# Split gate/up weight pieces kept in a DRAM scratch after the first token block and reloaded by DMA for later blocks

A Trainium2 kernel in raw Bass, reviewed for correctness before it was run.

## The reference

~~~python
import numpy as np
import jax
import jax.numpy as jnp
def _softmax(x, axis=-1):
    return jax.nn.softmax(x, axis=axis)
def _gelu(x):
    return jax.nn.gelu(x, approximate=True)
def _silu(x):
    return jax.nn.silu(x)
def _sigmoid(x):
    return jax.nn.sigmoid(x)
def _layernorm(x, axis=-1, eps=1e-05):
    m = jnp.mean(x, axis=axis, keepdims=True)
    v = jnp.var(x, axis=axis, keepdims=True)
    return (x - m) / jnp.sqrt(v + eps)
def _scatter_add(tgt, idx, src, axis=0):
    return tgt.at[idx].add(src)
def _segment_sum(src, seg, n):
    return jax.ops.segment_sum(src, seg, n)
kernel_name = 'mk_seq_postln_d1_jaxref_r4_a90ee1'
def setup_inputs(seed: int=0):
    np.random.seed(seed)
    _w = jnp.asarray
    def _L0_attn_setup():
        import jax, jax.numpy as jnp
        import numpy as np
        B, S, DM = (2, 512, 512)
        H, KVH, HD = (16, 4, 128)
        REP = H // KVH
        ROPE_BASE = 10000.0
        EPS = 1e-06
        def _rope_tables(seq_len, dim):
            inv_freq = 1.0 / ROPE_BASE ** (jnp.arange(0, dim, 2, dtype=jnp.float32) / dim)
            t = jnp.arange(seq_len, dtype=jnp.float32)
            freqs = jnp.outer(t, inv_freq)
            emb = jnp.concatenate([freqs, freqs], -1)
            return (jnp.cos(emb), jnp.sin(emb))
        def _rotate_half(x):
            d = x.shape[-1] // 2
            return jnp.concatenate([-x[..., d:], x[..., :d]], axis=-1)
        key = jax.random.key(seed)
        k0, k1, k2, k3, k4 = jax.random.split(key, 5)
        w = lambda k, o, i: jax.random.normal(k, (o, i), jnp.float32) * (1.0 / np.sqrt(i))
        return {'x': jax.random.normal(k0, (B, S, DM), jnp.float32), 'Wq': w(k1, H * HD, DM), 'Wk': w(k2, KVH * HD, DM), 'Wv': w(k3, KVH * HD, DM), 'Wo': w(k4, DM, H * HD)}
    _L0_attn_in = _L0_attn_setup()
    def _L0_ffn_setup():
        import jax, jax.numpy as jnp
        import numpy as np
        HIDDEN = 512
        INTER = 2048
        SCALE = 64.0
        def fwht(x):
            orig_shape = x.shape
            n = orig_shape[-1]
            x = x.reshape(-1, n)
            h = 1
            while h < n:
                x = x.reshape(-1, n // (2 * h), 2, h)
                a, b = (x[:, :, 0, :], x[:, :, 1, :])
                x = jnp.stack([a + b, a - b], axis=2).reshape(-1, n)
                h *= 2
            return (x / jnp.sqrt(jnp.asarray(n, x.dtype))).reshape(orig_shape)
        key = jax.random.key(seed)
        ks = jax.random.split(key, 8)
        inp = jax.random.normal(ks[0], (4, 512, HIDDEN), dtype=jnp.float32)
        SU_ug = jnp.where(jax.random.bernoulli(ks[1], 0.5, (HIDDEN,)), 1.0, -1.0).astype(jnp.float32)
        SU_dp = jnp.where(jax.random.bernoulli(ks[2], 0.5, (INTER,)), 1.0, -1.0).astype(jnp.float32)
        Wscale_ug = jax.random.uniform(ks[3], (2 * INTER,), jnp.float32, 0.5, 1.5)
        Wscale_dp = jax.random.uniform(ks[4], (HIDDEN,), jnp.float32, 0.5, 1.5)
        W_up = jax.random.normal(ks[5], (INTER, HIDDEN), dtype=jnp.float32) * 0.02
        W_gate = jax.random.normal(ks[6], (INTER, HIDDEN), dtype=jnp.float32) * 0.02
        W_down = jax.random.normal(ks[7], (HIDDEN, INTER), dtype=jnp.float32) * 0.02
        return {'input': inp, 'SU_ug': SU_ug, 'SU_dp': SU_dp, 'Wscale_ug': Wscale_ug, 'Wscale_dp': Wscale_dp, 'W_up': W_up, 'W_gate': W_gate, 'W_down': W_down}
    _L0_ffn_in = _L0_ffn_setup()
    _d = {'L0_attn_x': _L0_attn_in['x'], 'L0_attn_Wq': _L0_attn_in['Wq'], 'L0_attn_Wk': _L0_attn_in['Wk'], 'L0_attn_Wv': _L0_attn_in['Wv'], 'L0_attn_Wo': _L0_attn_in['Wo'], 'L0_ffn_SU_ug': _L0_ffn_in['SU_ug'], 'L0_ffn_SU_dp': _L0_ffn_in['SU_dp'], 'L0_ffn_Wscale_ug': _L0_ffn_in['Wscale_ug'], 'L0_ffn_Wscale_dp': _L0_ffn_in['Wscale_dp'], 'L0_ffn_W_up': _L0_ffn_in['W_up'], 'L0_ffn_W_gate': _L0_ffn_in['W_gate'], 'L0_ffn_W_down': _L0_ffn_in['W_down']}
    _x0 = _d['L0_attn_x']
    _d['L0_attn_x'] = jax.random.normal(jax.random.fold_in(jax.random.key(seed), 1), (1, 4096, 512), dtype=_x0.dtype)
    del _x0
    return _d
def reference(L0_attn_x, L0_attn_Wq, L0_attn_Wk, L0_attn_Wv, L0_attn_Wo, L0_ffn_SU_ug, L0_ffn_SU_dp, L0_ffn_Wscale_ug, L0_ffn_Wscale_dp, L0_ffn_W_up, L0_ffn_W_gate, L0_ffn_W_down):
    def _L0_attn_ref(x, Wq, Wk, Wv, Wo):
        import jax, jax.numpy as jnp
        import numpy as np
        B, S, DM = (2, 512, 512)
        H, KVH, HD = (16, 4, 128)
        REP = H // KVH
        ROPE_BASE = 10000.0
        EPS = 1e-06
        def _rope_tables(seq_len, dim):
            inv_freq = 1.0 / ROPE_BASE ** (jnp.arange(0, dim, 2, dtype=jnp.float32) / dim)
            t = jnp.arange(seq_len, dtype=jnp.float32)
            freqs = jnp.outer(t, inv_freq)
            emb = jnp.concatenate([freqs, freqs], -1)
            return (jnp.cos(emb), jnp.sin(emb))
        def _rotate_half(x):
            d = x.shape[-1] // 2
            return jnp.concatenate([-x[..., d:], x[..., :d]], axis=-1)
        bsz, seq_len, _ = x.shape
        q = (x @ Wq.T).reshape(bsz, seq_len, H, HD).transpose(0, 2, 1, 3)
        k = (x @ Wk.T).reshape(bsz, seq_len, KVH, HD).transpose(0, 2, 1, 3)
        v = (x @ Wv.T).reshape(bsz, seq_len, KVH, HD).transpose(0, 2, 1, 3)
        cos, sin = _rope_tables(seq_len, HD)
        cos, sin = (cos[None, None], sin[None, None])
        q = q * cos + _rotate_half(q) * sin
        k = k * cos + _rotate_half(k) * sin
        k = jnp.repeat(k, REP, axis=1)
        v = jnp.repeat(v, REP, axis=1)
        qf = jax.nn.elu(q) + 1.0
        kf = jax.nn.elu(k) + 1.0
        qf_t = qf.transpose(2, 0, 1, 3)
        kf_t = kf.transpose(2, 0, 1, 3)
        v_t = v.transpose(2, 0, 1, 3)
        def step(carry, inp):
            state, z = carry
            q_s, k_s, v_s = inp
            state = state + k_s[..., :, None] * v_s[..., None, :]
            z = z + k_s
            num = jnp.einsum('bhe,bhed->bhd', q_s, state)
            den = jnp.einsum('bhe,bhe->bh', q_s, z)[..., None] + EPS
            return ((state, z), num / den)
        init = (jnp.zeros((bsz, H, HD, HD), x.dtype), jnp.zeros((bsz, H, HD), x.dtype))
        _, out = jax.lax.scan(step, init, (qf_t, kf_t, v_t))
        out = out.transpose(1, 0, 2, 3).reshape(bsz, seq_len, H * HD)
        return out @ Wo.T
    def _L0_ffn_ref(input, SU_ug, SU_dp, Wscale_ug, Wscale_dp, W_up, W_gate, W_down):
        import jax, jax.numpy as jnp
        import numpy as np
        HIDDEN = 512
        INTER = 2048
        SCALE = 64.0
        def fwht(x):
            orig_shape = x.shape
            n = orig_shape[-1]
            x = x.reshape(-1, n)
            h = 1
            while h < n:
                x = x.reshape(-1, n // (2 * h), 2, h)
                a, b = (x[:, :, 0, :], x[:, :, 1, :])
                x = jnp.stack([a + b, a - b], axis=2).reshape(-1, n)
                h *= 2
            return (x / jnp.sqrt(jnp.asarray(n, x.dtype))).reshape(orig_shape)
        n = SU_ug.shape[0]
        x = input.reshape(-1, n)
        x = fwht(x * SU_ug) / SCALE
        x_up = x @ W_up.T * (Wscale_ug[:INTER] * SCALE)
        x_gate = x @ W_gate.T * (Wscale_ug[INTER:] * SCALE)
        x = jax.nn.silu(x_gate) * x_up
        x = fwht(x * SU_dp) / SCALE
        x = x @ W_down.T * (Wscale_dp * SCALE)
        return x.reshape(input.shape)
    x = L0_attn_x
    x = _layernorm(x + _L0_attn_ref(x, L0_attn_Wq, L0_attn_Wk, L0_attn_Wv, L0_attn_Wo), axis=-1)
    x = _layernorm(x + _L0_ffn_ref(x, L0_ffn_SU_ug, L0_ffn_SU_dp, L0_ffn_Wscale_ug, L0_ffn_Wscale_dp, L0_ffn_W_up, L0_ffn_W_gate, L0_ffn_W_down), axis=-1)
    return x
_drawn_inputs = setup_inputs
def setup_inputs(seed=0):
    import zlib
    import numpy as np
    out = dict(_drawn_inputs(seed))
    spreads = {}
    factors = {}
    for name, (base, spread) in spreads.items():
        noise = np.random.default_rng([zlib.crc32(name.encode()), seed]).standard_normal(out[name].shape)
        drawn = base * np.exp(spread * noise) if base else spread * noise
        out[name] = jnp.asarray(drawn.astype(out[name].dtype))
    for name, factor in factors.items():
        out[name] = (out[name] * factor).astype(out[name].dtype)
    return out
~~~

## The kernel before

This version passed the check below.

Parts that the change does not touch are left out, as marked.

~~~python
from contextlib import ExitStack
import numpy as np
import concourse.bass as bass
from concourse import mybir
F32 = mybir.dt.float32
F32R = mybir.dt.float32r
ALU = mybir.AluOpType
ACT = mybir.ActivationFunctionType
AX_X = mybir.AxisListType.X
P = 128
T = 4096
D = 512
DC = D // P
H, KV, HD = 16, 4, 128
G = H // KV
MT = 512
NM = T // MT
CH = 128
NCH = MT // CH
F = 2048
FB = F // P
EPS = 1e-5
BASE = 1152
ZEROINGS = 18
def f32(ap):
    return ap.bitcast(F32)
ORDER_PE = """
# ... lines 28 to 32 left out
ORDER_ACT = """
# ... lines 34 to 39 left out
ORDER_DVE = """
# ... lines 41 to 46 left out
ORDER_POOL = """
# ... lines 48 to 51 left out
ORDER_SP = """
# ... lines 53 to 56 left out
EVENTS = {"PE": events_in(ORDER_PE), "ACT": events_in(ORDER_ACT), "DVE": events_in(ORDER_DVE),
          "POOL": events_in(ORDER_POOL), "SP": events_in(ORDER_SP)}
START_PE = """
J00 J01 V0 V1 J02 V2 J03 V3 J04 J10 J11 T0 J12 C00 J13 C01 Z00 J14 U00 C02 Z01 J20 U01 C03 Z02 U02 Z03 D0 T1 C10
"""
START_ACT = """
# ... lines 63 to 66 left out
START_DVE = """
# ... lines 68 to 71 left out
START_POOL = """
I00 I01 L00 L01 I02 w09 L02 I03 w11 L03 I04 I10 L04 I11 L10 I12 G00 L11 I13 G01 L12 I14 L13 G02 L14 I20 G03
"""
START_SP = """
# ... lines 76 to 79 left out
START = {"PE": start_events(START_PE), "ACT": start_events(START_ACT), "DVE": start_events(START_DVE),
# ... lines 81 to 85 left out
FIRST_TILE = {"ACT": first_tile(ORDER_ACT, (("w17", "O02"), ("w18", "X20"), ("w19", "L20"), ("w20", "S22"), ("w21", "X23"), ("w22", "L23"), ("w23", "O11"))),
              "DVE": first_tile(ORDER_DVE, (("w17", "N10"), ("w18", "P12"), ("w19", "E21"), ("w20", "M23"), ("w21", "A12"), ("w22", "Y1"), ("w23", "P23"))),
              "POOL": first_tile(ORDER_POOL, ())}
POOL_PIECES = (9, 11)
NU = KV * NCH
NR = KV * (G + 1)
NT = G + 1
XS = 3
NW = H + KV + DC
NB = 3
JOBS = [e for e in EVENTS["PE"] if e[0] in "JVTD"]
def job_bank(kind, a, b=0):
    return [e[:3] for e in JOBS].index((kind, a, b)) % NB
START_JOBS = [e[:3] for e in START["PE"] if e[0] in "JVTD"]
START_ROUND = (job_bank("D", 0), job_bank("T", 1), job_bank("J", 2, 0), NB, NB + 1)
START_BANK = {job: START_ROUND[i % (NB + 2)] for i, job in enumerate(START_JOBS[:12])}
# ... lines 102 to 124 left out
LAST_PE = """
# ... lines 126 to 128 left out
LAST_DVE = """
N10 R20 A10 P12 E20 P13 M21 P14 R21 N11 A11 E21 Q2 M22 R22 M23 E22 R23 M24 E23 R24 N12 A12 P21 E24 A13 Y1 P22
M30 N13 P23 R30 P24 M31 A20 R31 E30 K2 E31 N20 A21 Q3 M32 R32 M33 N21 E32 R33 M34 A22 N22 R34 E33 Y2
A23 E34 N23 K3 N30 A30 A31 N31 P31 P32 A32 N32 N33 A33 P33 P34 Y3
"""
LAST_POOL = """
G10 I21 L20 G11 L21 I22 I23 I24 L22 L23 G12 L24 I30 G13 I31 G20 L30 G21 I32 L31 I33 I34 G22 L32 G23 L33 L34
G30 G31 G32 G33
"""
LAST_TILE = {"PE": events_in(LAST_PE), "DVE": events_in(LAST_DVE), "POOL": events_in(LAST_POOL)}
W_PARTS = ("g0", "g1", "u1", "S1", "S2", "S3", "S4")
X_PARTS = ("a0", "a1", "T2", "T1", "T3", "T4", "b1")
PRODUCTS = ("g0", "g1", "S2", "S1", "S3", "u1", "S4")
NP = len(PRODUCTS)
TWO = 2 * MT
NS2 = T // TWO
def phases(nc, xT, wq, wk, wv, cosT, sinT, x, wo, su, consts, wd, sd, wsd, wg, wu, wsg, wsu, num_d, den_d, rden_d, x1_d, x2_d, wd_d, out):
    ctx = ExitStack()
    NC = T // CH
    WP = 8
    QC = D // NM
    KB = DC // 2
    XR, HS, WDS = 2, 3, 3
    ZL = 5
    KZ = NS2 * 2 * FB - ZL
    with ctx:
        def sem(name):
            return ctx.enter_context(nc.semaphore(name))
        def at(kb, name, shape, dt=F32):
            return nc.alloc_sbuf_tensor_at(name, shape, dt, offset=int(BASE + 1024 * kb))
        wqh, wql = at(0, "wqh", [P, H, DC, HD], F32R), at(32, "wql", [P, H, DC, HD], F32R)
        wvh, wvl = at(88, "wvh", [P, DC, KV * HD], F32R), at(104, "wvl", [P, DC, KV * HD], F32R)
# ... lines 161 to 194 left out
        x_at = dict(zip(X_PARTS, ((124, 128), (140, 144), (22, 26), (30, 34), (38, 42), (46, 50), (54, 58))))
        xh = [at(x_at[n][0], f"xch{i}", [P, KB, MT], F32R) for i, n in enumerate(X_PARTS)]
        xl = [at(x_at[n][1], f"xcl{i}", [P, KB, MT], F32R) for i, n in enumerate(X_PARTS)]
        xq = at(104, "xcr", [P, 2, DC, MT])
        xt = [at(k, f"xct{i}", [P, KB, MT]) for i, k in enumerate((210, 214, 218, 176))]
        wh = [at(k, f"wch{i}", [P, NP, KB, P], F32R) for i, k in enumerate((96, 4))]
        wl = [at(k, f"wcl{i}", [P, NP, KB, P], F32R) for i, k in enumerate((64, 11))]
        wr = [at(k, f"wcr{i}", [P, 2, DC, P]) for i, k in enumerate((88, 84))]
        ws = at(92, "wcs", [P, 4, KB, P])
        wdr = [at(k, f"wdr{i}", [P, D]) for i, k in enumerate((0, 2, 154))]
        wdh, wdl = [at(72 + 4 * i, f"wdh{i}", [P, D], F32R) for i in range(2)], [at(74 + 4 * i, f"wdl{i}", [P, D], F32R) for i in range(2)]
        hb = [at(200 + 2 * f if f < 4 else 18 + 2 * (f - 4) if f < 6 else 180 + 2 * (f - 6), f"hb{f}", [P, MT])
# ... lines 207 to 209 left out
        tha, thb = at(138, "tha", [P, MT]), at(152, "thb", [P, MT])
        hh = [at(k, f"hh{i}", [P, MT], F32R) for i, k in enumerate((120, 156, 80))]
        hl = [at(k + 2, f"hl{i}", [P, MT], F32R) for i, k in enumerate((120, 156, 80))]
        wdz = [at(22 + 2 * i, f"wdz{i}", [P, D], F32R) for i in range(2 * ZL)]
# ... lines 214 to 224 left out
        pj = [ctx.enter_context(nc.psum_tensor(f"pj{i}", [P, MT], F32)) for i in range(NB)]
        psc = [ctx.enter_context(nc.psum_tensor(f"psc{i}", [P, G * CH], F32)) for i in range(2)]
        pnum = [ctx.enter_context(nc.psum_tensor(f"pnum{i}", [P, G * CH], F32)) for i in range(2)]
        pst = ctx.enter_context(nc.psum_tensor("pst", [P, KV * HD], F32))
        jobs_at = pj + pnum
        free = sorted(range(NB), key=lambda i: max(k for k, e in enumerate(JOBS) if not e[3] and job_bank(*e[:3]) == i))
        banks = [pj[free[0]], psc[0], psc[1], pj[free[1]], pj[free[2]], pnum[0], pnum[1], pst]
        py, pt, ph = [banks[0], banks[3]], [banks[i][:, :].rearrange("p (c t) -> p c t", c=DC) for i in (2, 1)], banks[4:]
        banks = [banks[:4], banks[4:]]
        x_v = x.rearrange("(n p) d -> n p d", p=CH)
        x1_v = x1_d.rearrange("(n p) d -> n p d", p=CH)
        out_v = out.rearrange("(n p) d -> n p d", p=CH)
        wa_in = [sem(f"wa_in{i}") for i in range(NW)]
# ... lines 238 to 265 left out
        o_done, o_hi, o_lo = sem("o_done"), sem("o_hi"), sem("o_lo")
        y_done = sem("y_done")
        r_done = sem("r_done")
        ln_step, rstd_done, x1_ready = sem("ln_step"), sem("rstd_done"), sem("x1_ready")
        x1_out = [sem("x1_out0"), sem("x1_out1")]
        tr_done = sem("tr_done")
        tr_free = sem("tr_free")
        bf_step, xs_hi = sem("bf_step"), sem("xs_hi")
        xs_lo = sem("xs_lo")
        had_done = sem("had_done")
        had_free = sem("had_free")
        x2_out = sem("x2_out")
        f_in, sc_in, sd_ready = sem("f_in"), sem("sc_in"), sem("sd_ready")
        f_step, f_hi, f_lo, f_mm, f_w, f_out = sem("f_step"), sem("f_hi"), sem("f_lo"), sem("f_mm"), sem("f_w"), sem("f_out")
        w_in, wd_in = [sem(f"wc_in{i}") for i in range(XR)], [sem(f"wd_in{i}") for i in range(WDS)]
        w_hi, w_lo, w_sum = sem("wc_hi"), sem("wc_lo"), sem("wc_sum")
        csc_in, sc_step = sem("scale_in"), sem("scale_step")
        xq_in = [sem(f"xcr_in{i}") for i in range(4)]
        x_sum, x_hi, x_lo = sem("xc_sum"), sem("xc_hi"), sem("xc_lo")
        product_done = sem("product_done")
        chain_out = sem("chain_out")
        sum_done = sem("sum_done")
        tanh_done, silu_done = sem("tanh_done"), sem("silu_done")
        ha_done, hb_done = sem("ha_done"), sem("hb_done")
        h_hi, h_lo, wd_hi, wd_lo = sem("h_hi"), sem("h_lo"), sem("wd_hi"), sem("wd_lo")
        d_done, yb_done, y_free = sem("down_done"), sem("yb_done"), sem("y_free")
        lnc_step, rc_done, o_ready = sem("lnc_step"), sem("rc_done"), sem("o_ready")
        x1_in = [sem(f"x1_in{i}") for i in range(2)]
        o_out = [sem(f"o_out{i}") for i in range(2)]
        def heads(a, i):
            return a[:, i * (H // WP):(i + 1) * (H // WP)].rearrange("p h n -> p (h n)")
        def flat(a):
            return a.rearrange("p c t -> p (c t)")
        def wide(a):
            return a.rearrange("p a c t -> p (a c t)")
        def raw_w(n, name):
# ... lines 302 to 312 left out
        W_PIECES = ((0, 2), (2, 3), (3, 7))
        def w_source(n, i):
            return (wr[n % XR][:, 0].rearrange("p c t -> p (c t)"), raw_w(n, "u1"), wide(ws[:]))[i]
        def gate_up_banks(m, f):
            g = banks[m % 2]
# ... lines 318 to 325 left out
        def wait_used(eng, k, back):
            if k >= KZ:
                eng.wait_ge(product_done, NS2 * FB * NP)
                return
            k -= back
# ... lines 331 to 343 left out
        def piece(i):
            kind, g, c = order[i]
            if kind == "V":
                return wv[:, g], rv[:, g, :], wvh[:, g, :], wvl[:, g, :]
            return [a.rearrange("p c e -> p (c e)") for a in
                    ((wk[:, g], rk[:, g], wkh[:, g], wkl[:, g]) if c == 0 else
# ... lines 350 to 373 left out
        LAST = NM - 1
        @block.tensor
        def _(pe):
# ... lines 377 to 456 left out
            def body(m, events, where):
                for kind, g, c, d in events:
# ... lines 459 to 519 left out
                    elif kind == "U":
# ... lines 521 to 527 left out
                        pe.wait_ge(a_ready, upto(m, d, NU, u))
                        for k, (a, b) in enumerate(((Vh, ah), (Vh, al), (Vl, ah))):
                            nc.tensor.matmul(num, a[:, c, hd], b[:, :, :], start=(k == 0), stop=False)
                        pe.wait_ge(s_lo, upto(m, d, NU, u))
                        for k, (a, b) in enumerate(((sh, qh), (sh, ql), (sl, qh))):
                            last = nc.tensor.matmul(num, a[:, :], b[:, 1:, tok], start=False, stop=(k == 2))
                        last.then_inc(unit_done, 1)
# ... lines 535 to 549 left out
            def product(m, f, i, bank, start):
                n = m * FB + f
                w = W_PARTS.index(PRODUCTS[i])
                if f == 0:
                    pe.wait_ge(x_lo, m * NP + i + 1)
                k = 0
                for c in range(KB):
                    for a, b in ((wh, xh), (wh, xl), (wl, xh)):
                        last = nc.tensor.matmul(bank[:, :], a[n % 2][:, w, c, :], b[i][:, c, :],
                                                start=(start and k == 0), stop=(k == 5), skip_group_check=True)
                        k += 1
                last.then_inc(product_done, 1)
            def down(k, chunks):
                f = k % FB
# ... lines 564 to 566 left out
                for t in chunks:
                    tok = slice(t * CH, (t + 1) * CH)
                    dh, dl, uh, ul = down_parts(k)
                    for i, (a, b) in enumerate(((uh, dh), (uh, dl), (ul, dh))):
                        last = nc.tensor.matmul(result_banks(k)[t][:, :], a[:, tok], b[:, :],
                                                start=(f == 0 and i == 0), stop=(f == FB - 1 and i == 2))
                    if f == FB - 1:
                        last.then_inc(yb_done, 1)
                    elif t == NCH - 1:
                        last.then_inc(d_done, 1)
            def gate_up(m, f):
                n = m * FB + f
                a, b, c = gate_up_banks(m, f)
                k = m * 2 * FB + f - 1
                if f == 0 and m:
                    pe.wait_ge(y_free, (2 * m - 1) * NCH)
                pe.wait_ge(w_lo, 3 * n + 1)
                if n == 0:
                    pe.wait_ge(r_done, NC - 1)
                if n == 1:
                    pe.wait_ge(tr_free, NC)
                if 5 <= n <= 8:
                    pe.wait_ge(had_free, LAST * DC + n - 4)
                if n >= 2:
                    pe.wait_ge(ha_done, n - 1)
                product(m, f, 0, a, True)
                if n == 0:
                    pe.wait_ge(tr_free, NC - 1)
                if n:
                    pe.wait_ge(sum_done, 3 * n - 2)
                product(m, f, 1, b, True)
                pe.wait_ge(w_lo, 3 * n + 3)
                pe.wait_ge(chain_out, 3 * n + 1)
                product(m, f, 2, a, False)
                if n == 0:
                    pe.wait_ge(r_done, NC)
                if n:
                    pe.wait_ge(sum_done, 3 * n)
                product(m, f, 3, c, True)
                pe.wait_ge(chain_out, 3 * n + 2)
                product(m, f, 4, a, False)
                if n == 0:
                    transposes(1, NC - 1, NC - 1)
                if 4 <= n <= 7:
                    last_transform(n - 4, gate_up_banks(m, f + 1)[0])
                if k >= 0:
                    if f == 1 and m:
# ... lines 614 to 621 left out
                if k >= 0:
                    down(k, (2, 3))
            for m in range(NS2):
                for f in range(FB):
                    gate_up(m, f)
                down(m * 2 * FB + FB - 1, range(NCH))
                pe.wait_ge(ha_done, (m + 1) * FB)
                pe.wait_ge(sum_done, 3 * (m + 1) * FB)
                for f in range(FB - 1 if m + 1 < NS2 else FB - ZL):
                    down(m * 2 * FB + FB + f, range(NCH))
            for t in range(NCH):
# ... lines 633 to 635 left out
        def _(act):
# ... lines 637 to 711 left out
                    fold_out(LAST)
                if j == 2 and at >= NCH:
                    columns(s, 0, n - 2, m * 4 - 2)
                if at >= 1 and (j != 1 or at == 1):
                    columns(1 - s, (j - 1) % NCH, n - 1, None)
                if at == NC - 2:
                    fold_hi(LAST)
                if j == 3 and at >= NCH:
                    evict(m - 1)
                if j == 3 and at < NC - 1:
                    fold_hi(m)
                if at == NC - 2:
                    for i in (0, 2, 1):
                        weights_hi(0, i)
            def weights_hi(n, i):
                if n < NS2 * FB:
                    act.wait_ge(w_in[n % XR], 32 * (n // XR + 1))
                    if n == 0:
                        act.wait_ge(o_lo, 2 * NC)
                    if i == 2:
                        act.wait_ge(w_sum, 4 * n + 4)
                    if n >= 2:
                        act.wait_ge(product_done, (n - 1) * NP)
                    a, b = W_PIECES[i]
                    nc.scalar.activation(wide(wh[n % 2][:, a:b]), w_source(n, i), ACT.Copy).then_inc(w_hi, 1)
            def columns_hi(m, i):
                if m < NS2:
                    if X_PARTS[i][0] == "T":
                        act.wait_ge(x_sum, 4 * m + (1, 3, 2, 4)[int(X_PARTS[i][1]) - 1])
                    else:
                        act.wait_ge(xq_in[("a0", "a1", "b0", "b1").index(X_PARTS[i])], 16 * (m + 1))
                    if m:
                        act.wait_ge(product_done, m * FB * NP)
                    nc.scalar.activation(flat(xh[i]), x_source(i), ACT.Copy).then_inc(x_hi, 1)
            def down_hi(k):
                act.wait_ge(wd_in[k % WDS], 16 * (k // WDS + 1))
                wait_used(act, k, 2)
                nc.scalar.activation(down_parts(k)[0][:, :], wdr[k % WDS][:, :], ACT.Copy).then_inc(wd_hi, 1)
            def second_hi(m, f):
# ... lines 751 to 755 left out
            def gate_up(m, f):
# ... lines 757 to 759 left out
                if n == 0:
                    act.wait_ge(y_done, NC)
                    columns_hi(0, 2)
                act.wait_ge(product_done, n * NP + 1)
                if n:
                    act.wait_ge(sum_done, 3 * n - 2)
                nc.scalar.activation(p1[:, :], a[:, :], ACT.Copy).then_inc(chain_out, 1)
                if n == 0:
                    for i in range(3, 6):
                        columns_hi(0, i)
                act.wait_ge(product_done, n * NP + 3)
                if n:
                    act.wait_ge(sum_done, 3 * n)
# ... lines 773 to 781 left out
                if n == 2:
                    split(LAST)
                act.wait_ge(product_done, n * NP + 5)
                if n:
                    act.wait_ge(sum_done, 3 * n - 1)
# ... lines 787 to 882 left out
        def _(dve):
# ... lines 884 to 974 left out
                    reciprocals(1, da)
                if j == 3 and at != NC - 1:
                    fold_lo(m)
                if j in (1, 2) and at >= NCH:
                    butterflies(m - 1, j - 1)
                if at == NC - 2:
                    fold_lo(LAST)
                if at == NC - 1:
                    dve.wait_ge(f_lo, NM)
                    weights_lo(0, 0)
                    columns_lo2(0, 0)
                    columns_lo2(0, 1)
                    weights_lo(0, 2)
                    weights_lo(0, 1)
            def weights_lo(n, i):
                if n < NS2 * FB:
                    dve.wait_ge(w_hi, 3 * n + ((1, 3, 2)[i] if n == 0 else i + 1))
                    a, b = W_PIECES[i]
                    nc.vector.tensor_tensor(wide(wl[n % 2][:, a:b]), w_source(n, i), f32(wide(wh[n % 2][:, a:b])),
                                            ALU.subtract).then_inc(w_lo, 1)
            def columns_lo2(m, i):
                if m < NS2:
                    dve.wait_ge(x_hi, m * NP + i + 1)
                    nc.vector.tensor_tensor(flat(xl[i]), x_source(i), f32(flat(xh[i])), ALU.subtract).then_inc(x_lo, 1)
            def down_lo(k):
                dve.wait_ge(wd_hi, k + 1)
                nc.vector.tensor_tensor(down_parts(k)[1][:, :], wdr[k % WDS][:, :], f32(down_parts(k)[0][:, :]),
                                        ALU.subtract).then_inc(wd_lo, 1)
            def residual(k, t):
                i = k * NCH + t
                dve.wait_ge(yb_done, i + 1)
# ... lines 1006 to 1028 left out
            def gate_up(m, f):
# ... lines 1030 to 1036 left out
                if n == 0:
                    sums(1, NC - 1, NC // 2 - 1, NC - 1)
                    columns_lo2(0, 2)
                    columns_lo2(0, 3)
                dve.wait_ge(product_done, n * NP + 2)
                dve.wait_ge(chain_out, 3 * n + 1)
                nc.vector.tensor_tensor(ga[:, :], b[:, :], p1[:, :], ALU.add).then_inc(sum_done, 1)
                if m and 2 <= f < 2 + 2 * NCH:
                    row_norm(back - 1 + (f - 2) // NCH, (f - 2) % NCH)
                if n == 0:
                    norm(1, NC - 1)
                    for i in range(4, NP):
                        columns_lo2(0, i)
                if n == 1:
# ... lines 1051 to 1063 left out
                down_lo(k)
                dve.wait_ge(product_done, n * NP + 6)
                dve.wait_ge(silu_done, 2 * n + 1)
                nc.vector.scalar_tensor_tensor(out=tha[:, :], in0=a[:, :], scalar=su2[:, f:f + 1], in1=tha[:, :],
                                               op0=ALU.mult, op1=ALU.mult).then_inc(ha_done, 1)
                dve.wait_ge(product_done, n * NP + 7)
                dve.wait_ge(chain_out, 3 * n + 2)
                nc.vector.tensor_tensor(gb[:, :], c[:, :], u2[:, :], ALU.add).then_inc(sum_done, 1)
# ... lines 1072 to 1169 left out
            dve.wait_ge(sc_step, 2)
            for m in range(NS2):
                for f in range(FB):
                    gate_up(m, f)
                for f in range(FB):
                    if f:
                        second_lo(m, f)
                    if f % 2 and f // 2 < NP:
                        columns_lo2(m + 1, f // 2)
                    if f in (0, 2, 4, 6):
                        residual(2 * m, f // 2)
                        if m + 1 == NS2:
                            row_norm(2 * m, f // 2)
                    if m + 1 == NS2 and f in (1, 3, 5, 7):
                        row_normed(2 * m, f // 2)
            for t in range(NCH):
                residual(2 * NS2 - 1, t)
                row_norm(2 * NS2 - 1, t)
                row_normed(2 * NS2 - 1, t)
        @block.gpsimd
        def _(pool):
# ... lines 1191 to 1214 left out
                    inverse_root(0)
                if j == 0:
                    scaled(m)
                if j < 2:
                    sums(m, 2 * j)
                    sums(m, 2 * j + 1)
                if at == NC - 2:
                    weight_sums(0)
                    for i in range(2):
                        column_sum(0, i)
                if at == NC - 1:
                    column_sum(0, 2)
                    pool.wait_ge(xs_lo, LAST)
                    column_sum(0, 3)
            def weight_sums(n):
                if n < NS2 * FB:
                    pool.wait_ge(w_in[n % XR], 32 * (n // XR + 1))
                    if n:
                        pool.wait_ge(w_lo, 3 * n)
                    nc.gpsimd.tensor_tensor(sum_w(1), raw_w(n, "u0"), raw_w(n, "u1"), ALU.add).then_inc(w_sum, 1)
                    nc.gpsimd.tensor_tensor(sum_w(3), raw_w(n, "g0"), raw_w(n, "u0"), ALU.subtract).then_inc(w_sum, 1)
                    pool.wait_ge(w_sum, 4 * n + 1)
                    nc.gpsimd.tensor_tensor(sum_w(2), sum_w(1), raw_w(n, "g0"), ALU.subtract).then_inc(w_sum, 1)
                    pool.wait_ge(w_sum, 4 * n + 3)
                    nc.gpsimd.tensor_tensor(sum_w(4), raw_w(n, "g1"), sum_w(2), ALU.subtract).then_inc(w_sum, 1)
            def column_sum(m, i):
                if m < NS2:
                    if i == 0:
                        for q in range(4):
                            pool.wait_ge(xq_in[q], 16 * (m + 1))
                        if m:
                            pool.wait_ge(x_lo, m * NP)
                    if i >= 2:
                        pool.wait_ge(x_sum, 4 * m + 2 * i - 3)
# ... lines 1249 to 1310 left out
        def _(sp):
            def load_wo(i):
                sp.wait_ge(j_done, NM * NR + 5 * (i + 1))
                if i >= 2:
                    sp.wait_ge(wo_hi, 2 * (i - 1))
                sp.dma_start(wor[:, i * G:(i + 1) * G, :], wo[:, i * G:(i + 1) * G]).then_inc(wo_in[i % 2], 16)
            def load_factors(s, n):
                row = rden_d[n:n + 1, :] if isinstance(n, int) else rden_d[bass.ds(n, 1), :]
                sp.dma_start(rb[s][:, :], row.broadcast_to([P, H * CH])).then_inc(rb_in[s], 16)
            def load_numerators(s, n):
                sp.dma_start(nt[s][:, :, :], num_d[n]).then_inc(nt_in[s], 16)
            def store_down(q):
                cols = slice(q * QC, (q + 1) * QC) if isinstance(q, int) else bass.ts(q, QC)
                sp.wait_ge(f_w, q + 1)
                sp.dma_start(wd_d[:, :, cols], fo[:, :, :]).then_inc(f_out, 16)
            def rows(d, p):
                return d.rearrange("n h t -> (n h t)").rearrange("(p q) -> p q", p=p)
# ... lines 1328 to 1331 left out
            def early():
# ... lines 1333 to 1335 left out
                sp.wait_ge(den_out, NM * KV * 16)
                sp.dma_start(da0[:, :], rows(den_d[0:NCH], P)).then_inc(d_in, 16)
                load_wo(0)
                for i in range(2):
# ... lines 1340 to 1343 left out
            def between(kind, g, c):
                if (kind, g, c) == ("O", 1, 1):
                    store_factors(0, da0)
                    sp.dma_start(suc[:, :], su).then_inc(sc_in, 16)
                    sp.dma_start(sdc[:, :], sd).then_inc(sc_in, 16)
                    sp.wait_ge(xa_lo, (NM + 1) * DC)
                    sp.dma_start(scb[:, :], wsd.broadcast_to([P, D])).then_inc(sc_in, 16)
                if (kind, g, c) == ("O", 1, 2):
                    sp.wait_ge(d_out, 16)
# ... lines 1353 to 1364 left out
            def step(m, j, at):
# ... lines 1366 to 1373 left out
                if at == NC - 3:
# ... lines 1375 to 1380 left out
                    load_weights(1)
                    sp.dma_start(sg[:, :], wsg).then_inc(csc_in, 16)
                    sp.dma_start(su2[:, :], wsu).then_inc(csc_in, 16)
                if at >= 1:
                    if at + 1 < NC:
# ... lines 1386 to 1390 left out
                    store_factors(1, da)
                    sp.wait_ge(d_out, 32)
                    load_factors(1 - s, n + 3)
                if j == 2:
                    sp.wait_ge(f_step, m * 10 + 10)
                    if at + NCH < NC:
                        cols = slice((m + 1) * QC, (m + 2) * QC) if isinstance(m, int) else bass.ds(m * QC + QC, QC)
                        sp.dma_start(fa[:, :, :], wd[:, :, cols]).then_inc(f_in, 16)
                if at == NC - 2:
                    store_down(m - 1)
                if j == 3 and at >= NCH:
                    if at != NC - 1:
                        store_down(m - 1)
                    sp.wait_ge(had_free, m * DC)
                    sp.dma_start(x2_d[m - 1], x2[:, :, :]).then_inc(x2_out, 16)
            def load_weights(n):
                if n < NS2 * FB:
                    if n >= XR:
                        sp.wait_ge(w_lo, 3 * (n - XR + 1))
                    for i, w in enumerate((wg, wu)):
                        sp.dma_start(wr[n % XR][:, i].rearrange("p c n -> p (c n)"),
                                     w[:, n % FB].rearrange("p c n -> p (c n)")).then_inc(w_in[n % XR], 16)
            def load_down(k):
                if k < NS2 * 2 * FB:
                    if k >= WDS:
                        sp.wait_ge(wd_lo, k - WDS + 1)
                    sp.dma_start(wdr[k % WDS][:, :], wd_d[:, k % FB, :]).then_inc(wd_in[k % WDS], 16)
            def load_columns(m, q):
                half, k = q // 2, q % 2
                sp.dma_start(xq[:, half, k * KB:(k + 1) * KB, :],
                             x2_d[2 * m + half, :, k * KB:(k + 1) * KB, :]).then_inc(xq_in[q], 16)
            def load_rows(k):
                if k < 2 * NS2:
                    if k >= 2:
                        sp.wait_ge(o_out[k % 2], 16 * NCH * (k // 2))
# ... lines 1426 to 1430 left out
            def body(m, events, where):
                if where == "end":
                    early()
                for kind, g, c, d in events:
                    u = g * NCH + c
                    if kind == "B" and not (where == "start" and g == DC - 1):
                        src = xT[m + (d if g == 3 else d + 1), :, g, :]
                        sp.wait_ge(xa_lo, upto(m, d, DC, (3, 1, 2, 0)[g]))
                        nc.sync.sem_inc(passed, 1)
                        sp.dma_start(xst[:, g % XS, :], src).then_inc(xst_in[g], 16)
                    elif kind == "S":
                        if where != "start":
                            sp.wait_ge(sin_done, upto(m, d, NR, -1))
                            sp.wait_ge(cos_done, upto(m, d, NR, -1))
                            sp.dma_start(cosb[:, :], cosT[:, bass.ts(m + d, MT)]).then_inc(cs_in, 16)
                            sp.dma_start(sinb[:, :], sinT[:, bass.ts(m + d, MT)]).then_inc(cs_in, 16)
                    elif kind == "O":
                        sp.wait_ge(num_free, upto(m, d, NU, u))
                        sp.dma_start(num_d[m * NCH + (d * NCH + c), :, g * G:(g + 1) * G, :],
                                     no[u % 2][:, :, :]).then_inc(num_out[u % 2], 16)
                    elif kind == "Y":
                        chunks = slice((m + d) * NCH, (m + d + 1) * NCH) if where != "middle" else bass.ds(m * NCH + d * NCH, NCH)
                        sp.wait_ge(den_free, upto(m, d, KV, g))
                        sp.dma_start(den_d[chunks, g * G:(g + 1) * G, :].rearrange("c h t -> h c t"),
                                     dn[0:P:P // G, :].rearrange("h (c t) -> h c t", c=NCH)).then_inc(den_out, 16)
                    if where == "end":
# ... lines 1457 to 1460 left out
            for c in range(XS):
                sp.dma_start(xst[:, c, :], xT[0, :, c, :]).then_inc(xst_in[c], 16)
            sp.dma_start(pr[-1][:, :], xT[0, :, DC - 1, :]).then_inc(xst_in[DC - 1], 16)
            for i in range(1, 6):
                load_piece(i)
            sp.dma_start(cosb[:, :], cosT[:, 0:MT]).then_inc(cs_in, 16)
            sp.dma_start(sinb[:, :], sinT[:, 0:MT]).then_inc(cs_in, 16)
            sp.dma_start(identb[:, :], consts[:, 0:P]).then_inc(c_in, 16)
            for i in range(6, NW):
                load_piece(i)
            sp.dma_start(had[:, :], consts[:, P:2 * P]).then_inc(mat_in, 16)
            bodies(sp, "SP", body)
            sp.wait_ge(num_out[0], (NM + 1) * NU * 8)
# ... lines 1474 to 1476 left out
            sp.wait_ge(den_out, (NM + 1) * KV * 16)
            sp.dma_start(da[:, :], rows(den_d[NCH:], P - P // NM)).then_inc(d_in, 16)
            sp.wait_ge(lo_done, (NM + 1) * NR)
            sp.wait_ge(z_product, (NM + 1) * H)
            sp.dma_start(fa[:, :, :], wd[:, :, 0:QC]).then_inc(f_in, 16)
            steps(sp, step)
            sp.wait_ge(x1_ready, NC)
# ... lines 1484 to 1492 left out
            for m in range(NS2):
                for f in range(FB):
                    if m == 0 and f == 9:
                        sp.wait_ge(had_free, NM * DC)
                        sp.dma_start(x2_d[LAST], xs[:, :, :]).then_inc(x2_out, 16)
                        sp.wait_ge(x2_out, 16 * NM)
                        load_rows(0)
                        load_rows(1)
                    if f == 0 and m + 1 < NS2:
                        sp.wait_ge(x_lo, (m + 1) * NP)
                        for q in range(4):
                            load_columns(m + 1, q)
                    if m and 3 <= f < 3 + 2 * NCH:
                        write_out(2 * m - 2 + (f - 3) // NCH, (f - 3) % NCH)
                    if m and f in (8, 13):
                        load_rows(2 * m + (f - 8) // 5)
                    load_weights(m * FB + f + 3)
                    load_down(m * 2 * FB + f + WDS)
                for f in range(FB):
                    if m + 1 == NS2 and f in (1, 3, 5, 7):
                        write_out(2 * m, f // 2)
                    load_down(m * 2 * FB + FB + f + WDS)
            for t in range(NCH):
                write_out(2 * NS2 - 1, t)
            for i in range(2):
                sp.wait_ge(o_out[i], 16 * NCH * NS2)
def kernel(L0_attn_x, L0_attn_Wq, L0_attn_Wk, L0_attn_Wv, L0_attn_Wo, L0_ffn_SU_ug, L0_ffn_SU_dp,
           L0_ffn_Wscale_ug, L0_ffn_Wscale_dp, L0_ffn_W_up, L0_ffn_W_gate, L0_ffn_W_down):
    import concourse.bacc as bacc
    from concourse.bass_utils import run_bass_kernel_spmd
    lay = np.ascontiguousarray
    x = np.asarray(L0_attn_x).reshape(T, D)
    def cols(v, n):
# ... lines 1526 to 1532 left out
    arrays = {
        "xT": lay(np.concatenate([x, x[:MT]]).reshape(NM + 1, MT, DC, P).transpose(0, 3, 2, 1)),
        "x": lay(x),
        "wq": lay(np.asarray(L0_attn_Wq).reshape(H, HD, DC, P).transpose(3, 0, 2, 1)),
        "wk": lay(np.asarray(L0_attn_Wk).reshape(KV, HD, DC, P).transpose(3, 0, 2, 1)),
        "wv": lay(np.asarray(L0_attn_Wv).reshape(KV * HD, DC, P).transpose(2, 1, 0)),
        "wo": lay(np.asarray(L0_attn_Wo).reshape(D, H, HD).transpose(2, 1, 0)),
        "wg": lay(np.asarray(L0_ffn_W_gate).reshape(FB, P, DC, P).transpose(3, 0, 2, 1)),
        "wu": lay(np.asarray(L0_ffn_W_up).reshape(FB, P, DC, P).transpose(3, 0, 2, 1)),
        "wd": lay(np.asarray(L0_ffn_W_down).reshape(D, FB, P).transpose(2, 1, 0)),
        "su": cols(L0_ffn_SU_ug, DC),
        "sd": cols(L0_ffn_SU_dp, FB),
        "wsu": cols(np.asarray(L0_ffn_Wscale_ug)[:F], FB),
        "wsg": cols(np.asarray(L0_ffn_Wscale_ug)[F:], FB),
        "wsd": lay(np.asarray(L0_ffn_Wscale_dp).reshape(1, D)),
        "cosT": lay(np.concatenate([cos, cos]).astype(np.float32)),
        "sinT": lay(np.concatenate([-sin, sin]).astype(np.float32)),
        "consts": lay(np.concatenate([np.eye(P, dtype=np.float32), had], axis=1)),
    }
    nc = bacc.Bacc("TRN2", target_bir_lowering=False, num_devices=1, dynamic_dma_scratch_size=1024)
    a = {}
    feed = {}
    for name, v in arrays.items():
        feed[f"in_{name}"] = v
        a[name] = nc.dram_tensor(f"in_{name}", v.shape, F32, kind="ExternalInput").ap()
    out = nc.dram_tensor("out", [T, D], F32, kind="ExternalOutput").ap()
    def scratch(name, shape):
        return nc.dram_tensor(name, shape, F32).ap()
    num_d = scratch("num_scratch", [T // CH, P, H, CH])
    den_d = scratch("den_scratch", [T // CH, H, CH])
    rden_d = scratch("rden_scratch", [T // CH, H * CH])
    x1_d = scratch("x1_scratch", [T, D])
    x2_d = scratch("x2_scratch", [NM, P, DC, MT])
    wd_d = scratch("wd_scratch", [P, FB, D])
    phases(nc, a["xT"], a["wq"], a["wk"], a["wv"], a["cosT"], a["sinT"], a["x"], a["wo"], a["su"], a["consts"], a["wd"], a["sd"],
           a["wsd"], a["wg"], a["wu"], a["wsg"], a["wsu"], num_d, den_d, rden_d, x1_d, x2_d, wd_d, out)
    r = run_bass_kernel_spmd(nc, [feed], core_ids=[0])
    return r.results[0]["out"].reshape(1, T, D)
~~~

## The change

The gate and up weights do not depend on the token block, yet their sums and hi/lo float32r parts were recomputed for each of the four 1024-token blocks. This version computes the parts only for the first block, stores `wh` and `wl` to `parts_d` as they are finished, and from the second block on loads them straight into the same double buffers. That removes the ACT, DVE and Pool work of `weights_hi`, `weights_lo` and `weight_sums` from three blocks out of four. The new semaphores `parts_out` and `parts_in` order the stores and loads against the splits and the matmuls.

~~~diff
--- before.py
+++ after.py
@@ -141,9 +141,9 @@
 PRODUCTS = ("g0", "g1", "S2", "S1", "S3", "u1", "S4")
 NP = len(PRODUCTS)
 TWO = 2 * MT
 NS2 = T // TWO
-def phases(nc, xT, wq, wk, wv, cosT, sinT, x, wo, su, consts, wd, sd, wsd, wg, wu, wsg, wsu, num_d, den_d, rden_d, x1_d, x2_d, wd_d, out):
+def phases(nc, xT, wq, wk, wv, cosT, sinT, x, wo, su, consts, wd, sd, wsd, wg, wu, wsg, wsu, num_d, den_d, rden_d, x1_d, x2_d, wd_d, parts_d, out):
     ctx = ExitStack()
     NC = T // CH
     WP = 8
     QC = D // NM
@@ -277,8 +277,9 @@
         x2_out = sem("x2_out")
         f_in, sc_in, sd_ready = sem("f_in"), sem("sc_in"), sem("sd_ready")
         f_step, f_hi, f_lo, f_mm, f_w, f_out = sem("f_step"), sem("f_hi"), sem("f_lo"), sem("f_mm"), sem("f_w"), sem("f_out")
         w_in, wd_in = [sem(f"wc_in{i}") for i in range(XR)], [sem(f"wd_in{i}") for i in range(WDS)]
+        parts_out, parts_in = sem("parts_out"), [sem(f"parts_in{i}") for i in range(2)]
         w_hi, w_lo, w_sum = sem("wc_hi"), sem("wc_lo"), sem("wc_sum")
         csc_in, sc_step = sem("scale_in"), sem("scale_step")
         xq_in = [sem(f"xcr_in{i}") for i in range(4)]
         x_sum, x_hi, x_lo = sem("xc_sum"), sem("xc_hi"), sem("xc_lo")
@@ -579,9 +580,12 @@
                 a, b, c = gate_up_banks(m, f)
                 k = m * 2 * FB + f - 1
                 if f == 0 and m:
                     pe.wait_ge(y_free, (2 * m - 1) * NCH)
-                pe.wait_ge(w_lo, 3 * n + 1)
+                if n < FB:
+                    pe.wait_ge(w_lo, 3 * n + 1)
+                else:
+                    pe.wait_ge(parts_in[n % 2], 32 * ((n - FB) // 2 + 1))
                 if n == 0:
                     pe.wait_ge(r_done, NC - 1)
                 if n == 1:
                     pe.wait_ge(tr_free, NC)
@@ -594,9 +598,10 @@
                     pe.wait_ge(tr_free, NC - 1)
                 if n:
                     pe.wait_ge(sum_done, 3 * n - 2)
                 product(m, f, 1, b, True)
-                pe.wait_ge(w_lo, 3 * n + 3)
+                if n < FB:
+                    pe.wait_ge(w_lo, 3 * n + 3)
                 pe.wait_ge(chain_out, 3 * n + 1)
                 product(m, f, 2, a, False)
                 if n == 0:
                     pe.wait_ge(r_done, NC)
@@ -723,16 +728,17 @@
                 if at == NC - 2:
                     for i in (0, 2, 1):
                         weights_hi(0, i)
             def weights_hi(n, i):
-                if n < NS2 * FB:
+                if n < FB:
                     act.wait_ge(w_in[n % XR], 32 * (n // XR + 1))
                     if n == 0:
                         act.wait_ge(o_lo, 2 * NC)
                     if i == 2:
                         act.wait_ge(w_sum, 4 * n + 4)
                     if n >= 2:
                         act.wait_ge(product_done, (n - 1) * NP)
+                        act.wait_ge(parts_out, 32 * (n - 1))
                     a, b = W_PIECES[i]
                     nc.scalar.activation(wide(wh[n % 2][:, a:b]), w_source(n, i), ACT.Copy).then_inc(w_hi, 1)
             def columns_hi(m, i):
                 if m < NS2:
@@ -986,9 +992,9 @@
                     columns_lo2(0, 1)
                     weights_lo(0, 2)
                     weights_lo(0, 1)
             def weights_lo(n, i):
-                if n < NS2 * FB:
+                if n < FB:
                     dve.wait_ge(w_hi, 3 * n + ((1, 3, 2)[i] if n == 0 else i + 1))
                     a, b = W_PIECES[i]
                     nc.vector.tensor_tensor(wide(wl[n % 2][:, a:b]), w_source(n, i), f32(wide(wh[n % 2][:, a:b])),
                                             ALU.subtract).then_inc(w_lo, 1)
@@ -1226,9 +1232,9 @@
                     column_sum(0, 2)
                     pool.wait_ge(xs_lo, LAST)
                     column_sum(0, 3)
             def weight_sums(n):
-                if n < NS2 * FB:
+                if n < FB:
                     pool.wait_ge(w_in[n % XR], 32 * (n // XR + 1))
                     if n:
                         pool.wait_ge(w_lo, 3 * n)
                     nc.gpsimd.tensor_tensor(sum_w(1), raw_w(n, "u0"), raw_w(n, "u1"), ALU.add).then_inc(w_sum, 1)
@@ -1402,10 +1408,22 @@
                     if at != NC - 1:
                         store_down(m - 1)
                     sp.wait_ge(had_free, m * DC)
                     sp.dma_start(x2_d[m - 1], x2[:, :, :]).then_inc(x2_out, 16)
+            def store_parts(n):
+                if n < FB:
+                    sp.wait_ge(w_lo, 3 * n + 3)
+                    for i, a in enumerate((wh, wl)):
+                        sp.dma_start(parts_d[n, i], f32(wide(a[n % 2][:]))).then_inc(parts_out, 16)
+            def load_parts(n):
+                if FB <= n < NS2 * FB:
+                    if n == FB:
+                        sp.wait_ge(parts_out, 32 * FB)
+                    sp.wait_ge(product_done, (n - 1) * NP)
+                    for i, a in enumerate((wh, wl)):
+                        sp.dma_start(f32(wide(a[n % 2][:])), parts_d[n % FB, i]).then_inc(parts_in[n % 2], 16)
             def load_weights(n):
-                if n < NS2 * FB:
+                if n < FB:
                     if n >= XR:
                         sp.wait_ge(w_lo, 3 * (n - XR + 1))
                     for i, w in enumerate((wg, wu)):
                         sp.dma_start(wr[n % XR][:, i].rearrange("p c n -> p (c n)"),
@@ -1505,9 +1523,13 @@
                     if m and 3 <= f < 3 + 2 * NCH:
                         write_out(2 * m - 2 + (f - 3) // NCH, (f - 3) % NCH)
                     if m and f in (8, 13):
                         load_rows(2 * m + (f - 8) // 5)
+                    load_parts(m * FB + f + 1)
                     load_weights(m * FB + f + 3)
+                    if m == 0 and f == 0:
+                        store_parts(0)
+                    store_parts(m * FB + f + 1)
                     load_down(m * 2 * FB + f + WDS)
                 for f in range(FB):
                     if m + 1 == NS2 and f in (1, 3, 5, 7):
                         write_out(2 * m, f // 2)
@@ -1563,8 +1585,9 @@
     rden_d = scratch("rden_scratch", [T // CH, H * CH])
     x1_d = scratch("x1_scratch", [T, D])
     x2_d = scratch("x2_scratch", [NM, P, DC, MT])
     wd_d = scratch("wd_scratch", [P, FB, D])
+    parts_d = scratch("parts_scratch", [FB, 2, P, NP * (DC // 2) * P])
     phases(nc, a["xT"], a["wq"], a["wk"], a["wv"], a["cosT"], a["sinT"], a["x"], a["wo"], a["su"], a["consts"], a["wd"], a["sd"],
-           a["wsd"], a["wg"], a["wu"], a["wsg"], a["wsu"], num_d, den_d, rden_d, x1_d, x2_d, wd_d, out)
+           a["wsd"], a["wg"], a["wu"], a["wsg"], a["wsu"], num_d, den_d, rden_d, x1_d, x2_d, wd_d, parts_d, out)
     r = run_bass_kernel_spmd(nc, [feed], core_ids=[0])
     return r.results[0]["out"].reshape(1, T, D)
~~~

## The check

The check is the build for the chip, then a run in the instruction-level simulator with its race detector on. The run must end, and the outputs must be finite and agree with the reference within bounds. The ways it can end:

A. it passes
B. a data race: two accesses to the same memory (SBUF, PSUM or DRAM) that nothing orders, a PSUM bank conflict among them
C. a semaphore race: a wait that different increments can meet, or an increment or clear that is not ordered with a wait and can change what the wait sees
D. deadlock or hang: instructions wait on each other for ever, whether the build finds the cycle, the simulator stops, or the run times out
E. NaN or inf turns up in an output or on the way
F. wrong values: finite, but they differ from the reference by more than the check allows
G. a read of memory that was never written or still holds another tile's data, or an access out of bounds
H. the build refuses the kernel: no space, an operand or instruction that the hardware rules do not allow, or a check of the builder such as low-precision accumulation
I. the chip stops the program with an error

## The review, before the run

Sizes: FB = 16 and NS2 = 4, so n runs 0..63. The split covers n < 16 and the reload covers 16..63. Each part is 7·2·128 = 1792 fp32 per partition, about 0.9 MB per DMA, with two DMAs per n.

**Reload side, safe.**
- `load_parts(n)` waits `product_done >= (n-1)*NP`, so products up to n-2, the last users of slot n%2, are finished.
- At n = 16 it also waits `parts_out >= 32 * FB`. That is the grand total, so every store has landed before any reload. This covers both the DRAM read-after-write and the SBUF reuse.
- `parts_in` has one semaphore per slot. PE waits 32, 64, … on it. The load of n+2 follows `product_done` of n, hence follows PE's wait for n, so no two loads mix on one semaphore.

**Trip counts and deadlock, safe in the lines shown.**
- Store 0 and store 1 are issued at f=0, and store f+1 at trip f. Store 15 is therefore issued at f=14, before `load_parts(16)` at f=15.
- `w_lo` ends at 48, and store 15 needs exactly 48. PE uses `w_lo` only for n < 16.
- `load_parts(64)` is a no-op.
- `weights_hi(n)` needs store n-2, issued at trip n-3. That trip needs `w_lo >= 3(n-1)`, from the previous weights. No cycle appears.

**Shapes, dtypes and numerics.** `wide(...)` gives [128, 1792], matching `parts_d[n, i]`. `f32()` on both sides avoids a casting DMA on the SP queue. The values are already rounded to float32r, so the bits are unchanged. A remaining doubt is a builder rule that might want the producer of a float32r operand to write float32r, since the reload writes it as fp32.

**Store side, least trust.** `wh[n%2]` and `wl[n%2]` are read by the store DMA and overwritten by `weights_hi(n+2)` and `weights_lo(n+2)`. The only protection is `act.wait_ge(parts_out, 32 * (n - 1))`, where `parts_out` is one semaphore for all stores of both slots.

Take trip m=0, f=0 on SP:
1. `load_weights(3)` first waits `w_lo >= 3*(3-2+1) = 6`, so weights 0 and 1 are both split.
2. `store_parts(0)` needs 3 and `store_parts(1)` needs 6. Both are already met, so four DMAs go out with nothing between them.
3. They will add 64 in all to `parts_out`.
4. ACT's `weights_hi(2, i)` waits for 32, meaning "store 0 is done". Any two of the four completions make 32, for example both `wh` stores while `wl[0]` is still being read.

The pattern continues. For n = 3 the wait is 64. Store 2 is issued once `w_lo >= 9`, which does not require store 1 to be complete. Nothing in the code orders store n-1's increments after the wait for `32*(n-1)`.

Sharing the SP queue does not repair this. The Trainium skill's page "DMA: Bandwidth & Descriptors" says completion is not FIFO per issuing engine and asks for one semaphore per in-flight slot.

Much of the rest of the kernel follows that rule: `w_in[n % XR]`, `wd_in[k % WDS]`, `num_out[u % 2]`, `o_out[k % 2]`, a separate `wa_in` for each startup piece, and the new `parts_in[n % 2]`. `parts_out` is the exception with a partial wait. A per-slot pair `parts_out[n % 2]`, waited at `32 * (n // 2)`, would fix it: store n is issued only after `w_lo` of n, which follows that slot's wait.

The same weakness also permits an SBUF overwrite under a store. The ambiguous wait is the more direct report. If the detector treats one queue's completions as ordered, the version passes.

Chances: A 22%, B 9%, C 57%, D 3%, E 0.5%, F 1%, G 1%, H 6%, I 0.5%.

Forecast: C

## The result

The version failed with a semaphore race.

~~~text
SemaphoreRace: Activation (I-9888) waits for semaphore $217 parts_out >= 32, which can be met by SP (I-17283) (incremented it to 16), SP (I-17284) (incremented it to 32) and also by SP (I-17286) (incremented it to 48), SP (I-17287) (incremented it to 64): on hardware the wait may pass after either.
~~~

## The repair

A later version passed the same check. Against the failing version:

~~~diff
--- before.py
+++ after.py
@@ -272,19 +272,19 @@
         tr_free = sem("tr_free")
         bf_step, xs_hi = sem("bf_step"), sem("xs_hi")
         xs_lo = sem("xs_lo")
         had_done = sem("had_done")
         had_free = sem("had_free")
         x2_out = sem("x2_out")
         f_in, sc_in, sd_ready = sem("f_in"), sem("sc_in"), sem("sd_ready")
         f_step, f_hi, f_lo, f_mm, f_w, f_out = sem("f_step"), sem("f_hi"), sem("f_lo"), sem("f_mm"), sem("f_w"), sem("f_out")
         w_in, wd_in = [sem(f"wc_in{i}") for i in range(XR)], [sem(f"wd_in{i}") for i in range(WDS)]
-        parts_out, parts_in = sem("parts_out"), [sem(f"parts_in{i}") for i in range(2)]
+        parts_out, parts_in = [sem(f"parts_out{i}") for i in range(2)], [sem(f"parts_in{i}") for i in range(2)]
         w_hi, w_lo, w_sum = sem("wc_hi"), sem("wc_lo"), sem("wc_sum")
         csc_in, sc_step = sem("scale_in"), sem("scale_step")
         xq_in = [sem(f"xcr_in{i}") for i in range(4)]
         x_sum, x_hi, x_lo = sem("xc_sum"), sem("xc_hi"), sem("xc_lo")
         product_done = sem("product_done")
         chain_out = sem("chain_out")
         sum_done = sem("sum_done")
         tanh_done, silu_done = sem("tanh_done"), sem("silu_done")
         ha_done, hb_done = sem("ha_done"), sem("hb_done")
@@ -731,19 +731,19 @@
             def weights_hi(n, i):
                 if n < FB:
                     act.wait_ge(w_in[n % XR], 32 * (n // XR + 1))
                     if n == 0:
                         act.wait_ge(o_lo, 2 * NC)
                     if i == 2:
                         act.wait_ge(w_sum, 4 * n + 4)
                     if n >= 2:
                         act.wait_ge(product_done, (n - 1) * NP)
-                        act.wait_ge(parts_out, 32 * (n - 1))
+                        act.wait_ge(parts_out[n % 2], 32 * (n // 2))
                     a, b = W_PIECES[i]
                     nc.scalar.activation(wide(wh[n % 2][:, a:b]), w_source(n, i), ACT.Copy).then_inc(w_hi, 1)
             def columns_hi(m, i):
                 if m < NS2:
                     if X_PARTS[i][0] == "T":
                         act.wait_ge(x_sum, 4 * m + (1, 3, 2, 4)[int(X_PARTS[i][1]) - 1])
                     else:
                         act.wait_ge(xq_in[("a0", "a1", "b0", "b1").index(X_PARTS[i])], 16 * (m + 1))
                     if m:
@@ -1407,23 +1407,24 @@
                 if j == 3 and at >= NCH:
                     if at != NC - 1:
                         store_down(m - 1)
                     sp.wait_ge(had_free, m * DC)
                     sp.dma_start(x2_d[m - 1], x2[:, :, :]).then_inc(x2_out, 16)
             def store_parts(n):
                 if n < FB:
                     sp.wait_ge(w_lo, 3 * n + 3)
                     for i, a in enumerate((wh, wl)):
-                        sp.dma_start(parts_d[n, i], f32(wide(a[n % 2][:]))).then_inc(parts_out, 16)
+                        sp.dma_start(parts_d[n, i], f32(wide(a[n % 2][:]))).then_inc(parts_out[n % 2], 16)
             def load_parts(n):
                 if FB <= n < NS2 * FB:
                     if n == FB:
-                        sp.wait_ge(parts_out, 32 * FB)
+                        for i in range(2):
+                            sp.wait_ge(parts_out[i], 16 * FB)
                     sp.wait_ge(product_done, (n - 1) * NP)
                     for i, a in enumerate((wh, wl)):
                         sp.dma_start(f32(wide(a[n % 2][:])), parts_d[n % FB, i]).then_inc(parts_in[n % 2], 16)
             def load_weights(n):
                 if n < FB:
                     if n >= XR:
                         sp.wait_ge(w_lo, 3 * (n - XR + 1))
                     for i, w in enumerate((wg, wu)):
                         sp.dma_start(wr[n % XR][:, i].rearrange("p c n -> p (c n)"),
~~~

## Why

The fault is one semaphore for two stores in flight, with a wait on part of its total. `store_parts` ends with `.then_inc(parts_out, 16)` for both slots. ACT waits with `act.wait_ge(parts_out, 32 * (n - 1))` before it writes `wh[n % 2]` again.

**The message, counted out.** A threshold of 32 arises only at n = 2, so I-9888 belongs to `weights_hi(2, i)`. Which of the three `i` it is, the message does not say. Only `store_parts` increments `parts_out`, with two DMAs per call, so its first four increments in SP's code order are:
- I-17283 (to 16): `wh` of store 0.
- I-17284 (to 32): `wl` of store 0.
- I-17286 (to 48): `wh` of store 1.
- I-17287 (to 64): `wl` of store 1.

All four are issued in SP's trip m=0, f=0. There `load_weights(3)` waits for `w_lo >= 6`, then `store_parts(0)` waits for 3 and `store_parts(1)` for 6. Both are already met, so nothing separates the stores. Weights 0 and 1 alone produce `w_lo` = 6, so ACT's wait at n = 2 need not have passed before store 1 is issued.

Two of these four completions make 32. The wait is meant to say "store 0 has been read out of slot 0". It may equally pass on both halves of store 1, or on one half of each. ACT's other waits there, on `w_in`, on `product_done >= 7` and, for `i == 2`, on `w_sum`, say nothing about stores having finished. By the same code the ambiguity returns at n = 3 with a threshold of 64, which store 2 can help to meet. The message shows only the first case.

**The repair.** Three parts of it work together:
- `parts_out` becomes a list of two semaphores, and the store increments `parts_out[n % 2]`. Stores 0 and 1 can no longer be added together.
- ACT waits with `act.wait_ge(parts_out[n % 2], 32 * (n // 2))`. For n = 2 and 3 this is 32, for n = 15 it is 224. Store n-2 is the (n // 2)-th store of its slot, so the number is exact.
- `load_parts` waits for `16 * FB` = 256 on each semaphore, eight stores of 32. The old `32 * FB` was a grand total and was not ambiguous. This line changes only because the semaphore was split.

The next store on a slot is store n itself. It waits for `w_lo >= 3 * n + 3`, which needs all three low pieces of n. Those need all three high pieces, each issued after ACT's wait. So the increments of store n always come after the wait for store n-2. At most one store per slot is open when the wait is evaluated, and only that store can meet it.

This is a cure and does not merely silence the check. The same wait is what keeps ACT, and DVE behind it through `w_hi`, from writing a slot that a store is still reading. Under the old form that overwrite was possible.

The `n < FB` guards, PE's switch to `parts_in`, the fp32 views in the DMAs and the shape of `parts_d` have nothing to do with it. The repaired version keeps them all and passes.

The evidence does not settle whether an overwrite would have occurred in the simulated timing. The checker stopped at the ambiguous wait.

## On a chip

It could do harm on a chip: the Trainium skill's page "DMA: Bandwidth & Descriptors" says that completion is not FIFO per issuing engine and that a second DMA's early engine increments can fill the count for a first one. ACT or DVE could then overwrite a slot under its store, leaving wrong parts in `parts_d` that every later block reloads, and nothing in the code would detect it. How often the timing would allow it is not shown, and nothing was run on a chip.

## The review in hindsight

The review named the fault and the letter. The deciding step was counting SP's first trip: `load_weights(3)` already demands `w_lo >= 6`, so "four DMAs go out with nothing between them" and they add 64 against a wait for 32. The message shows these same four increments. Comparing `parts_out` with the per-slot `parts_in[n % 2]`, `w_in[n % XR]` and `o_out[k % 2]` made the exception stand out.

The proposed remedy, `parts_out[n % 2]` waited at `32 * (n // 2)`, is the repair's. It omits the consequence that the `load_parts` wait for `32 * FB` must become `16 * FB` on each semaphore. Left at 512 on one slot's semaphore, which only reaches 256, that wait would never be met.

One step in the deadlock check is loose: "issued at trip n-3" gives trip -1 for n = 2. Store 0 goes out at trip 0, behind `w_lo >= 6`. That count comes from weights 0 and 1, so the conclusion that no cycle appears still holds.

The two reservations, a builder rule on float32r producers and a detector that takes one queue's completions as ordered, were both answered: the repaired version keeps the fp32 reload and passes, and the detector objected.

## What to carry to other kernels

When a change adds DMAs out of a double buffer, list the transfers that can be in flight at once and ask which increments can meet each wait. A wait for less than the total of everything that may have been issued on one semaphore by then does not by itself name a transfer, even when all come from one queue. Give each slot its own semaphore, count its waits in uses of that slot, and show that the slot's next transfer cannot be issued until the wait has passed. When a semaphore is split, recompute every other wait on it, the final totals included.
